# Pacing of the final expert-output gathers on the Pool queue, with a small scratch buffer added to the hand-laid SBUF map

A Trainium2 kernel in raw Bass, reviewed for correctness before it was run.

## The reference

~~~python
import numpy as np
import jax
import jax.numpy as jnp
def _softmax(x, axis=-1):
    return jax.nn.softmax(x, axis=axis)
def _gelu(x):
    return jax.nn.gelu(x, approximate=True)
def _silu(x):
    return jax.nn.silu(x)
def _sigmoid(x):
    return jax.nn.sigmoid(x)
def _layernorm(x, axis=-1, eps=1e-05):
    m = jnp.mean(x, axis=axis, keepdims=True)
    v = jnp.var(x, axis=axis, keepdims=True)
    return (x - m) / jnp.sqrt(v + eps)
def _scatter_add(tgt, idx, src, axis=0):
    return tgt.at[idx].add(src)
def _segment_sum(src, seg, n):
    return jax.ops.segment_sum(src, seg, n)
kernel_name = 'mk_seq_postln_d2_jaxref_r4_d4237e'
def setup_inputs(seed: int=0):
    np.random.seed(seed)
    _w = jnp.asarray
    def _L0_attn_setup():
        import jax, jax.numpy as jnp
        import numpy as np
        import math
        B, N, D, H, G = (4, 512, 256, 16, 512)
        HD = D // H
        MAX_SEQ = 512
        STRIDE = (G - 1) / max(MAX_SEQ - 1, 1)
        def _forward(x, Wqkvg, bqkvg, wave_frequency, wave_damping, wave_phase, field_coupling, Wout, bout):
            b, n, d = x.shape
            qkvg = x @ Wqkvg.T + bqkvg
            q, k, v, gate_raw = jnp.split(qkvg, 4, axis=-1)
            to_heads = lambda t: t.reshape(b, n, H, HD).transpose(0, 2, 1, 3)
            q, k, v = (to_heads(q), to_heads(k), to_heads(v))
            seq_pos = jnp.arange(n, dtype=jnp.float32)
            field_pos = jnp.clip(seq_pos * STRIDE, 0.0, G - 2)
            idx_lo = jnp.clip(field_pos.astype(jnp.int32), 0, G - 2)
            idx_hi = idx_lo + 1
            frac = jnp.clip(field_pos - idx_lo.astype(jnp.float32), 0.0, 1.0)
            w_lo = (1.0 - frac)[None, None, :, None]
            w_hi = frac[None, None, :, None]
            q_feat = jax.nn.elu(q) + 1.0
            k_feat = jax.nn.elu(k) + 1.0
            deposit = k_feat * v
            field = jnp.zeros((b, H, G, HD), deposit.dtype)
            field = field.at[:, :, idx_lo, :].add(deposit * w_lo)
            field = field.at[:, :, idx_hi, :].add(deposit * w_hi)
            t = jnp.arange(G, dtype=jnp.float32)
            alpha = jax.nn.softplus(wave_damping)[:, None]
            omega = wave_frequency[:, None]
            phi = wave_phase[:, None]
            kernels = jnp.exp(-alpha * t[None, :]) * jnp.cos(omega * t[None, :] + phi)
            kernels = kernels / jnp.clip(jnp.sum(jnp.abs(kernels), axis=1, keepdims=True), 1e-08)
            kernel_fft = jnp.fft.rfft(kernels, n=2 * G, axis=-1)
            field_fft = jnp.fft.rfft(field, n=2 * G, axis=2)
            convolved = jnp.fft.irfft(field_fft * kernel_fft[None, :, :, None], n=2 * G, axis=2)[:, :, :G, :]
            coupling = jax.nn.softmax(field_coupling, axis=-1)
            field_c = jnp.einsum('ij,bjgd->bigd', coupling, convolved)
            gathered = field_c[:, :, idx_lo, :] * w_lo + field_c[:, :, idx_hi, :] * w_hi
            wave_output = q_feat * gathered
            gate = jax.nn.sigmoid(gate_raw).reshape(b, n, H, HD).transpose(0, 2, 1, 3)
            output = (wave_output * gate).transpose(0, 2, 1, 3).reshape(b, n, d)
            return output @ Wout.T + bout
        key = jax.random.key(seed)
        ks = jax.random.split(key, 5)
        x = jax.random.normal(ks[0], (B, N, D), jnp.float32)
        Wqkvg = jax.random.normal(ks[1], (4 * D, D), jnp.float32) * 0.02
        Wqkvg = Wqkvg.at[3 * D:].set(0.0)
        bqkvg = jnp.concatenate([jnp.zeros(3 * D, jnp.float32), jnp.full((D,), 2.0, jnp.float32)])
        wave_frequency = jnp.linspace(0.3, 4.0, H, dtype=jnp.float32)
        wave_damping = jnp.linspace(-3.0, 0.5, H, dtype=jnp.float32)
        wave_phase = jnp.linspace(0.0, math.pi, H, dtype=jnp.float32)
        field_coupling = jnp.eye(H, dtype=jnp.float32) + jax.random.normal(ks[2], (H, H), jnp.float32) * 0.01
        Wout = jax.random.normal(ks[3], (D, D), jnp.float32) * 0.02
        bout = jnp.zeros(D, jnp.float32)
        return dict(x=x, Wqkvg=Wqkvg, bqkvg=bqkvg, wave_frequency=wave_frequency, wave_damping=wave_damping, wave_phase=wave_phase, field_coupling=field_coupling, Wout=Wout, bout=bout)
    _L0_attn_in = _L0_attn_setup()
    def _L0_ffn_setup():
        import jax, jax.numpy as jnp
        import numpy as np
        BLOCK = 16
        _GRID = jnp.array([0.0, 0.5, 1.0, 1.5, 2.0, 3.0, 4.0, 6.0], dtype=jnp.float32)
        _MID = jnp.array([0.25, 0.75, 1.25, 1.75, 2.5, 3.5, 5.0], dtype=jnp.float32)
        def fp4_quant_dequant(x):
            shape = x.shape
            xb = x.reshape(shape[:-1] + (shape[-1] // BLOCK, BLOCK))
            scale = jnp.max(jnp.abs(xb), axis=-1, keepdims=True) / 6.0
            scale = jnp.maximum(scale, jnp.float32(1e-12))
            xn = xb / scale
            idx = jnp.searchsorted(_MID, jnp.abs(xn))
            q = _GRID[idx] * jnp.sign(xn) * scale
            return q.reshape(shape)
        def fp4_linear(x, w):
            xq = fp4_quant_dequant(x)
            wq = fp4_quant_dequant(w)
            return jnp.einsum('bsk,nk->bsn', xq, wq)
        key = jax.random.key(seed)
        k1, k2, k3, k4 = jax.random.split(key, 4)
        H, I = (256, 704)
        x = jax.random.normal(k1, (4, 1024, H), dtype=jnp.float32)
        w_gate = jax.random.normal(k2, (I, H), dtype=jnp.float32) * 0.02
        w_up = jax.random.normal(k3, (I, H), dtype=jnp.float32) * 0.02
        w_down = jax.random.normal(k4, (H, I), dtype=jnp.float32) * 0.02
        return {'x': x, 'w_gate': w_gate, 'w_up': w_up, 'w_down': w_down}
    _L0_ffn_in = _L0_ffn_setup()
    def _L1_attn_setup():
        import jax, jax.numpy as jnp
        import numpy as np
        B, N, DIM_IN, DIM_INNER, DIM_OUT, WINDOW = (4, 1024, 256, 256, 256, 128)
        key = jax.random.key(seed)
        k1, k2, k3, k4 = jax.random.split(key, 4)
        x = jax.random.normal(k1, (B, N, DIM_IN), dtype=jnp.float32)
        w_qkv = jax.random.normal(k2, (DIM_IN, 3 * DIM_INNER), dtype=jnp.float32) / np.sqrt(DIM_IN)
        w_out = jax.random.normal(k3, (DIM_INNER, DIM_OUT), dtype=jnp.float32) / np.sqrt(DIM_INNER)
        b_out = jax.random.normal(k4, (DIM_OUT,), dtype=jnp.float32) * 0.01
        return {'x': x, 'w_qkv': w_qkv, 'w_out': w_out, 'b_out': b_out}
    _L1_attn_in = _L1_attn_setup()
    def _L1_ffn_setup():
        import jax, jax.numpy as jnp
        import numpy as np
        TOP_K = 2
        EPS = 1e-20
        key = jax.random.key(seed)
        ks = jax.random.split(key, 8)
        B, S, H, E, D = (4, 512, 256, 8, 512)
        s = 0.02
        return {'x': jax.random.normal(ks[0], (B, S, H), dtype=jnp.float32), 'Wr': jax.random.normal(ks[1], (H, E), dtype=jnp.float32) * s, 'Wg': jax.random.normal(ks[2], (E, H, D), dtype=jnp.float32) * s, 'Wu': jax.random.normal(ks[3], (E, H, D), dtype=jnp.float32) * s, 'Wd': jax.random.normal(ks[4], (E, D, H), dtype=jnp.float32) * s, 'Sg': jax.random.normal(ks[5], (H, D), dtype=jnp.float32) * s, 'Su': jax.random.normal(ks[6], (H, D), dtype=jnp.float32) * s, 'Sd': jax.random.normal(ks[7], (D, H), dtype=jnp.float32) * s}
    _L1_ffn_in = _L1_ffn_setup()
    _d = {'L0_attn_x': _L0_attn_in['x'], 'L0_attn_Wqkvg': _L0_attn_in['Wqkvg'], 'L0_attn_bqkvg': _L0_attn_in['bqkvg'], 'L0_attn_wave_frequency': _L0_attn_in['wave_frequency'], 'L0_attn_wave_damping': _L0_attn_in['wave_damping'], 'L0_attn_wave_phase': _L0_attn_in['wave_phase'], 'L0_attn_field_coupling': _L0_attn_in['field_coupling'], 'L0_attn_Wout': _L0_attn_in['Wout'], 'L0_attn_bout': _L0_attn_in['bout'], 'L0_ffn_w_gate': _L0_ffn_in['w_gate'], 'L0_ffn_w_up': _L0_ffn_in['w_up'], 'L0_ffn_w_down': _L0_ffn_in['w_down'], 'L1_attn_w_qkv': _L1_attn_in['w_qkv'], 'L1_attn_w_out': _L1_attn_in['w_out'], 'L1_attn_b_out': _L1_attn_in['b_out'], 'L1_ffn_Wr': _L1_ffn_in['Wr'], 'L1_ffn_Wg': _L1_ffn_in['Wg'], 'L1_ffn_Wu': _L1_ffn_in['Wu'], 'L1_ffn_Wd': _L1_ffn_in['Wd'], 'L1_ffn_Sg': _L1_ffn_in['Sg'], 'L1_ffn_Su': _L1_ffn_in['Su'], 'L1_ffn_Sd': _L1_ffn_in['Sd']}
    _x0 = _d['L0_attn_x']
    _d['L0_attn_x'] = jax.random.normal(jax.random.fold_in(jax.random.key(seed), 1), (4, 1024, 256), dtype=_x0.dtype)
    del _x0
    return _d
def reference(L0_attn_x, L0_attn_Wqkvg, L0_attn_bqkvg, L0_attn_wave_frequency, L0_attn_wave_damping, L0_attn_wave_phase, L0_attn_field_coupling, L0_attn_Wout, L0_attn_bout, L0_ffn_w_gate, L0_ffn_w_up, L0_ffn_w_down, L1_attn_w_qkv, L1_attn_w_out, L1_attn_b_out, L1_ffn_Wr, L1_ffn_Wg, L1_ffn_Wu, L1_ffn_Wd, L1_ffn_Sg, L1_ffn_Su, L1_ffn_Sd):
    def _L0_attn_ref(x, Wqkvg, bqkvg, wave_frequency, wave_damping, wave_phase, field_coupling, Wout, bout):
        import jax, jax.numpy as jnp
        import numpy as np
        import math
        B, N, D, H, G = (4, 512, 256, 16, 512)
        HD = D // H
        MAX_SEQ = 512
        STRIDE = (G - 1) / max(MAX_SEQ - 1, 1)
        def _forward(x, Wqkvg, bqkvg, wave_frequency, wave_damping, wave_phase, field_coupling, Wout, bout):
            b, n, d = x.shape
            qkvg = x @ Wqkvg.T + bqkvg
            q, k, v, gate_raw = jnp.split(qkvg, 4, axis=-1)
            to_heads = lambda t: t.reshape(b, n, H, HD).transpose(0, 2, 1, 3)
            q, k, v = (to_heads(q), to_heads(k), to_heads(v))
            seq_pos = jnp.arange(n, dtype=jnp.float32)
            field_pos = jnp.clip(seq_pos * STRIDE, 0.0, G - 2)
            idx_lo = jnp.clip(field_pos.astype(jnp.int32), 0, G - 2)
            idx_hi = idx_lo + 1
            frac = jnp.clip(field_pos - idx_lo.astype(jnp.float32), 0.0, 1.0)
            w_lo = (1.0 - frac)[None, None, :, None]
            w_hi = frac[None, None, :, None]
            q_feat = jax.nn.elu(q) + 1.0
            k_feat = jax.nn.elu(k) + 1.0
            deposit = k_feat * v
            field = jnp.zeros((b, H, G, HD), deposit.dtype)
            field = field.at[:, :, idx_lo, :].add(deposit * w_lo)
            field = field.at[:, :, idx_hi, :].add(deposit * w_hi)
            t = jnp.arange(G, dtype=jnp.float32)
            alpha = jax.nn.softplus(wave_damping)[:, None]
            omega = wave_frequency[:, None]
            phi = wave_phase[:, None]
            kernels = jnp.exp(-alpha * t[None, :]) * jnp.cos(omega * t[None, :] + phi)
            kernels = kernels / jnp.clip(jnp.sum(jnp.abs(kernels), axis=1, keepdims=True), 1e-08)
            kernel_fft = jnp.fft.rfft(kernels, n=2 * G, axis=-1)
            field_fft = jnp.fft.rfft(field, n=2 * G, axis=2)
            convolved = jnp.fft.irfft(field_fft * kernel_fft[None, :, :, None], n=2 * G, axis=2)[:, :, :G, :]
            coupling = jax.nn.softmax(field_coupling, axis=-1)
            field_c = jnp.einsum('ij,bjgd->bigd', coupling, convolved)
            gathered = field_c[:, :, idx_lo, :] * w_lo + field_c[:, :, idx_hi, :] * w_hi
            wave_output = q_feat * gathered
            gate = jax.nn.sigmoid(gate_raw).reshape(b, n, H, HD).transpose(0, 2, 1, 3)
            output = (wave_output * gate).transpose(0, 2, 1, 3).reshape(b, n, d)
            return output @ Wout.T + bout
        return _forward(x, Wqkvg, bqkvg, wave_frequency, wave_damping, wave_phase, field_coupling, Wout, bout)
    def _L0_ffn_ref(x, w_gate, w_up, w_down):
        import jax, jax.numpy as jnp
        import numpy as np
        BLOCK = 16
        _GRID = jnp.array([0.0, 0.5, 1.0, 1.5, 2.0, 3.0, 4.0, 6.0], dtype=jnp.float32)
        _MID = jnp.array([0.25, 0.75, 1.25, 1.75, 2.5, 3.5, 5.0], dtype=jnp.float32)
        def fp4_quant_dequant(x):
            shape = x.shape
            xb = x.reshape(shape[:-1] + (shape[-1] // BLOCK, BLOCK))
            scale = jnp.max(jnp.abs(xb), axis=-1, keepdims=True) / 6.0
            scale = jnp.maximum(scale, jnp.float32(1e-12))
            xn = xb / scale
            idx = jnp.searchsorted(_MID, jnp.abs(xn))
            q = _GRID[idx] * jnp.sign(xn) * scale
            return q.reshape(shape)
        def fp4_linear(x, w):
            xq = fp4_quant_dequant(x)
            wq = fp4_quant_dequant(w)
            return jnp.einsum('bsk,nk->bsn', xq, wq)
        gate = fp4_linear(x, w_gate)
        y = fp4_linear(x, w_up)
        h = jax.nn.silu(gate) * y
        return fp4_linear(h, w_down)
    def _L1_attn_ref(x, w_qkv, w_out, b_out):
        import jax, jax.numpy as jnp
        import numpy as np
        B, N, DIM_IN, DIM_INNER, DIM_OUT, WINDOW = (4, 1024, 256, 256, 256, 128)
        b, n, _ = x.shape
        w = WINDOW
        scale = DIM_INNER ** (-0.5)
        qkv = jnp.einsum('bnd,de->bne', x, w_qkv)
        q, k, v = jnp.split(qkv, 3, axis=-1)
        nw = n // w
        win = lambda t: t.reshape(b, nw, w, DIM_INNER)
        q, k, v = (win(q), win(k), win(v))
        kp = jnp.pad(k, ((0, 0), (1, 0), (0, 0), (0, 0)))
        k2 = jnp.concatenate([kp[:, :-1], kp[:, 1:]], axis=2)
        v2 = k2
        sim = jnp.einsum('bwid,bwjd->bwij', q, k2) * scale
        i, j = (w, 2 * w)
        mask = jnp.triu(jnp.ones((i, j), dtype=bool), j - i + 1)
        mask_value = -jnp.finfo(sim.dtype).max
        sim = jnp.where(mask[None, None], mask_value, sim)
        attn = jax.nn.softmax(sim, axis=-1)
        out = jnp.einsum('bwij,bwjd->bwid', attn, v2)
        out = out.reshape(b, n, DIM_INNER)[:, :n]
        return jnp.einsum('bnd,de->bne', out, w_out) + b_out
    def _L1_ffn_ref(x, Wr, Wg, Wu, Wd, Sg, Su, Sd):
        import jax, jax.numpy as jnp
        import numpy as np
        TOP_K = 2
        EPS = 1e-20
        B, S, H = x.shape
        T = B * S
        xt = x.reshape(T, H)
        scores = jax.nn.softmax(xt @ Wr, axis=-1)
        topk_w, topk_idx = jax.lax.top_k(scores, TOP_K)
        topk_w = topk_w / (topk_w.sum(axis=-1, keepdims=True) + EPS)
        g = jax.nn.silu(jnp.einsum('th,ehd->etd', xt, Wg))
        u = jnp.einsum('th,ehd->etd', xt, Wu)
        out_all = jnp.einsum('etd,edh->eth', g * u, Wd)
        tok = jnp.arange(T)[:, None]
        gathered = out_all[topk_idx, tok, :]
        out = jnp.sum(gathered * topk_w[..., None], axis=1).reshape(B, S, H)
        shared = jax.nn.silu(x @ Sg) * (x @ Su) @ Sd
        return out + shared
    x = L0_attn_x
    x = _layernorm(x + _L0_attn_ref(x, L0_attn_Wqkvg, L0_attn_bqkvg, L0_attn_wave_frequency, L0_attn_wave_damping, L0_attn_wave_phase, L0_attn_field_coupling, L0_attn_Wout, L0_attn_bout), axis=-1)
    x = _layernorm(x + _L0_ffn_ref(x, L0_ffn_w_gate, L0_ffn_w_up, L0_ffn_w_down), axis=-1)
    x = _layernorm(x + _L1_attn_ref(x, L1_attn_w_qkv, L1_attn_w_out, L1_attn_b_out), axis=-1)
    x = _layernorm(x + _L1_ffn_ref(x, L1_ffn_Wr, L1_ffn_Wg, L1_ffn_Wu, L1_ffn_Wd, L1_ffn_Sg, L1_ffn_Su, L1_ffn_Sd), axis=-1)
    return x
_drawn_inputs = setup_inputs
def setup_inputs(seed=0):
    import zlib
    import numpy as np
    out = dict(_drawn_inputs(seed))
    spreads = {'L0_attn_bout': (0.0, 0.1)}
    factors = {'L1_attn_b_out': 6.247,
     'L1_ffn_Wr': 3.867,
     'L1_ffn_Wg': 3.368,
     'L1_ffn_Wu': 3.339,
     'L1_ffn_Wd': 3.336,
     'L1_ffn_Sg': 3.046,
     'L1_ffn_Su': 3.006,
     'L1_ffn_Sd': 3.026}
    for name, (base, spread) in spreads.items():
        noise = np.random.default_rng([zlib.crc32(name.encode()), seed]).standard_normal(out[name].shape)
        drawn = base * np.exp(spread * noise) if base else spread * noise
        out[name] = jnp.asarray(drawn.astype(out[name].dtype))
    for name, factor in factors.items():
        out[name] = (out[name] * factor).astype(out[name].dtype)
    return out
~~~

## The kernel before

This version passed the check below.

Parts that the change does not touch are left out, as marked.

~~~python
import concourse.bass as bass
from concourse import mybir
from contextlib import ExitStack
F32 = mybir.dt.float32
F32R = mybir.dt.float32r
BF16, F16 = mybir.dt.bfloat16, mybir.dt.float16
U32, U16 = mybir.dt.uint32, mybir.dt.uint16
ALU = mybir.AluOpType
ACT = mybir.ActivationFunctionType
AX = mybir.AxisListType
P = 128
B, N, D = 4, 1024, 256
T = B * N
NT = T // P
TB = N // P
KD = D // P
NCH = T // 512
CH = 512
HEADS, G = 16, 512
HD = D // HEADS
LAST = G - 2
EPS = 1e-5
SCALE = D ** -0.5
TWO_PI = 6.2831850
ROUND = 12582912.0
C_ID, C_IOTA, C_CAUSAL, C_CHAN = 0, 128, 640, 896
C_HALF = 912
C_EPS = 920
C_TRI, C_ONE, C_DOWN = 928, 1056, 1184
C_TOKEN = 1192
C_END = 1224
FF = 704
FFP = 768
FT = FFP // P
E = 8
EH = 512
EW = 2 * KD * EH + EH // P * D
SLOT = 2 * EW
NE = 2 * NT + E - 1
TOKEN_0 = T // 2
DIRECT = 6
GROUPS = ((DIRECT, 8),) + tuple((i, min(i + 4, NE)) for i in range(8, NE, 4))
STAGES = 6
PARTS = 2 * (2 * KD * EH + EH // P * D) // (2 * D)
SLOTS = 3
AHEAD = 2
RX = 6
ORDER = ((0, 1, 6, 7, 4, 5, 2, 3), (4, 5, 2, 3, 0, 1, 6, 7))
COLUMN = (0, 1, 6, 7, 2, 3, 4, 5)
FEATURE = ((1, 5, 3), (3, 5, 1))
NP = NT // 2
EARLY_AT = 76 * 1024
TOP = 133 * 1024
BLK = 16
BELOW_ONE = 1 - 2.0 ** -24
MAGIC = 1.0625 * 2.0 ** 22
XB, HB = 2 * D // BLK, 2 * FF // BLK
# ... lines 58 to 64 left out
def build(nc, cst, xT, x, wqkvgT, wave_cols, bias_cols, coupling_rows, woutT, bout, wgu_rows, wd_rows, wqk_T, wo_rows, bo, wr, experts, out):
    ctx = ExitStack()
    with ctx:
        place = {"at": 0, "top": 0}
        def sb(name, shape, dt=F32):
            size = 2 if dt in (BF16, F16) else 4
            for s in shape[1:]:
                size *= s
            t = nc.alloc_sbuf_tensor_at(name, shape, dt, offset=base + place["at"])
            place["at"] += (size + 31) // 32 * 32
            place["top"] = max(place["top"], place["at"])
            return t
        def sem(name):
            return ctx.enter_context(nc.semaphore(name))
        arena = ctx.enter_context(nc.sbuf_tensor("arena", [P, 206 * 1024 // 4], F32))
        base = nc.sbuf_base - 206 * 1024
        PS = ctx.enter_context(nc.psum_tensor("PS", [P, 8, 512], F32))
        X = sb("X", [P, NT, D])
        C = sb("C", [P, C_END])
        ident = C[:, C_ID:C_ID + P]
        st6 = sb("st6", [P, 8, 6])
        mv = sb("mv", [P, 8, 2])
        rstd = sb("rstd", [P, 8])
        zrow = sb("zrow", [P, D])
        kept = place["at"]
        XS = nc.dram_tensor("tokens_by_expert", [NE * P, D], F32).ap()
        XD = nc.dram_tensor("tokens", [T, D], F32).ap()
        XTD = nc.dram_tensor("tokens_transposed", [NCH, P, KD, CH], F32).ap()
        YS = nc.dram_tensor("expert_outputs", [NE * P, D], F32).ap()
        ld_b2 = sem("ld_b2")
        WQh, WQl = sb("WQh", [P, KD, 4 * D], F32R), sb("WQl", [P, KD, 4 * D], F32R)
        xraw = sb("xraw", [P, 2, KD, CH])
        xh, xl = sb("xh", [P, 2, KD, CH], F32R), sb("xl", [P, 2, KD, CH], F32R)
        eq, rq, eg, ek, rk = (sb(n, [P, 2, CH]) for n in ("eq", "rq", "eg", "ek", "rk"))
        qf, kf = sb("qf", [P, 2, CH]), sb("kf", [P, 2, CH])
        features_end = place["at"]
        MC = sb("MC", [P, KD, D])
        place["at"] += 3 * 4 * KD * D
        QG = sb("QG", [P, KD, 2, N])
        DEP = sb("DEP", [P, KD, CH])
        dsum = sb("dsum", [P, KD, 2])
        cosA, sinA, cosB, sinB = (sb(n, [P, KD, CH]) for n in ("cosA", "sinA", "cosB", "sinB"))
        F1, F2, S1, S2 = (sb(n, [P, KD, CH]) for n in ("F1", "F2", "S1", "S2"))
        Y = sb("Y", [P, KD, CH])
        place["at"] += 4 * KD * CH
        gcol = sb("gcol", [P, KD])
        wave_at = place["at"] + 4 * KD * N
        Wv = sb("Wv", [P, 2, KD, N])
        place["at"] += 4 * KD * N
        wc = sb("wc", [P, 3, KD])
        bc = sb("bc", [P, 8])
        nbc = sb("nbc", [P, 2])
        ob, obr = sb("ob", [2, D]), sb("obr", [2, 2, D], F32R)
        onr = sb("onr", [2, P], F32R)
        nmr = sb("nmr", [P, 8])
        sm = sb("sm", [P, 24, KD])
        cpl, cpe = sb("cpl", [P, KD, HEADS]), sb("cpe", [P, KD, HEADS])
        cs = sb("cs", [P, 4, KD])
        wraw = nc.alloc_sbuf_tensor_at("wraw", [P, KD, 4 * D], F32, offset=base + wave_at)
        woraw = sb("woraw", [P, KD, D])
        place["at"] = kept + 32 * 1024
        WGh, WGl = sb("WGh", [P, 2 * KD, FFP], F32R), sb("WGl", [P, 2 * KD, FFP], F32R)
        bx, bm = sb("bx", [P, 2, 2 * D]), sb("bm", [P, 2, 2 * D], BF16)
        bq = sb("bq", [P, 2 * D])
        assert place["at"] <= features_end
        WD = sb("WD", [P, FT, D])
        place["at"] += 4 * FT * D
        hx, hm = sb("hx", [P, 2, 2 * FF]), sb("hm", [P, 2, 2 * FF], BF16)
        qsc, qinv = sb("qsc", [P, 2, XB + HB]), sb("qinv", [P, XB + HB])
        hq = sb("hq", [P, 2, 2, FFP])
        bxh, bxl = sb("bxh", [P, 2, 2, KD, P], F32R), sb("bxl", [P, 2, 2, KD, P], F32R)
        bmv, brs, bnm = sb("bmv", [P, 2, 2, 2]), sb("brs", [P, 2, 2]), sb("bnm", [P, 2, 2])
        hv = sb("hv", [P, 2, FF])
        ffn_end = place["at"]
        place["at"] = kept
        wrow = sb("wrow", [P, 3, 2 * FFP])
        wsc, winv = sb("wsc", [P, 2, 2 * FFP // BLK]), sb("winv", [P, 2 * FFP // BLK])
        wq1 = [sb("wq1_0", [P, 2 * FFP])]
        wq2 = sb("wq2", [P, 2, 2 * FFP], BF16)
        assert place["at"] <= kept + 32 * 1024
        place["at"] = kept + 32 * 1024 + 4 * 2 * FFP
        wq1.append(sb("wq1_1", [P, 2 * FFP]))
        place["at"] = kept
        hs = sb("hs", [P, 2, FF])
        assert place["at"] <= kept + 4 * 4 * FFP
        place["at"] = ffn_end
        htf = sb("htf", [P, 2, FT, P])
        (ld_b, q_scaled, q_sized, q_grid, wq_b, wt, wt_hi, wt_lo, xq_n, xq_m, xq_a, xq_b, xt, xt_hi, xt_lo, gu, hs_done, hq_b, ht, ht_hi,
         down, b_sum, b_mv, b_rs, b_ln, up_) = (sem("b_" + n) for n in (
            "ld", "q_scaled", "q_sized", "q_grid", "wq_b", "wt", "wt_hi", "wt_lo", "xq_n", "xq_m", "xq_a", "xq_b", "xt", "xt_hi", "xt_lo",
            "gu", "hs_done", "hq_b", "ht", "ht_hi", "down", "sum", "mv", "rs", "ln", "up"))
        assert place["at"] <= kept + TOP
        place["at"] = kept + TOP
        rx = sb("rx", [P, RX, KD, CH])
        place["at"] = kept + TOP + 8 * 1024
        cw = sb("cw", [P, 3, KD, D])
        cwh, cwl = sb("cwh", [P, 3, KD, D], F32R), sb("cwl", [P, 3, KD, D], F32R)
        QKh, QKl = sb("QKh", [P, 2, KD, D], F32R), sb("QKl", [P, 2, KD, D], F32R)
        ob2 = sb("ob2", [P, D])
        place["at"] = kept
        XTh, XTl = sb("XTh", [P, 2, KD, P + CH], F32R), sb("XTl", [P, 2, KD, P + CH], F32R)
        YTh, YTl = sb("YTh", [P, 2, KD, CH], F32R), sb("YTl", [P, 2, KD, CH], F32R)
        Zh, Zl = sb("Zh", [P, 2, 5, D], F32R), sb("Zl", [P, 2, 5, D], F32R)
        cmv, crs, cnm = sb("cmv", [P, 2, 4, 2]), sb("crs", [P, 2, 4]), sb("cnm", [P, 2, 4])
        sc = sb("sc", [P, 4, D])
        sneg, ssum, sinv = (sb(n, [P, 4]) for n in ("sneg", "ssum", "sinv"))
        PTh, PTl = sb("PTh", [P, 4, D], F32R), sb("PTl", [P, 4, D], F32R)
        assert place["at"] <= kept + EARLY_AT
        (c_ld, c_whi, c_wlo, c_wp, c_whi2, c_wlo2, c_xt, c_xhi, c_xlo, c_y, c_yhi, c_ylo, c_z, c_zhi, c_zlo, c_sim, c_max,
         c_exp, c_pt, c_phi, c_plo, c_pv, c_res, c_bias, c_mv, c_rs, c_ln) = (sem("c_" + n) for n in (
            "ld", "whi", "wlo", "wp", "whi2", "wlo2", "xt", "xhi", "xlo", "y", "yhi", "ylo", "z", "zhi", "zlo", "sim", "max",
            "exp", "pt", "phi", "plo", "pv", "res", "bias", "mv", "rs", "ln"))
        place["at"] = kept + EARLY_AT
        place["at"] += 4 * SLOT
        SWh, SWl = sb("SWh", [P, EW], F32R), sb("SWl", [P, EW], F32R)
        shared_raw = nc.alloc_sbuf_tensor_at("shared_raw", [P, EW], F32, offset=base + place["at"] - 4 * EW)
        wrr = sb("wrr", [P, KD, P])
        pos = sb("pos", [P, 2, NT], mybir.dt.int32)
        token_of = sb("token_of", [P, NE], mybir.dt.int32)
        freed = sb("freed", [P, 4])
        gate = sb("gate", [P, 2, NT])
        of_tile = sb("of_tile", [P, NE + 1], mybir.dt.int32)
        cum_tiles = sb("cum_tiles", [P, E], mybir.dt.int32)
        xe = sb("xe", [P, 2, D])
        ye = sb("ye", [P, 2, D])
        assert place["at"] <= kept + TOP
        Hh, Hl = sb("Hh", [P, 4, CH], F32R), sb("Hl", [P, 4, CH], F32R)
        gs, hb = sb("gs", [P, 2, EH]), sb("hb", [P, 2, EH])
        wide_down = nc.alloc_sbuf_tensor_at("wide_down", [P, EH // P * D], F32, offset=base + place["at"] + 4 * 1024)
        inner = [nc.alloc_sbuf_tensor_at(f"inner{c}", [P, 4, CH], F32, offset=base + place["at"] - 8 * 1024 * (3 - c)) for c in range(AHEAD)]
        heh, hel = sb("heh", [P, 2, 4, P], F32R), sb("hel", [P, 2, 4, P], F32R)
        place["at"] = kept
        in_tile = sb("in_tile", [P, NT, 2, NE + 1], F16)
        inc_ = sb("inc_", [P, NT, E])
        tri, ones = sb("tri", [P, P], F32R), sb("ones", [P, P], F32R)
        rt = [sb(f"rt{i}", [P, NT]) for i in range(6)]
        r8 = [sb(f"r8{i}", [P, E]) for i in range(5)]
        assert place["at"] <= kept + 12 * 1024
        place["at"] = kept + TOP + 30112
        oh2, slot, tot, tmp = (sb(n, [P, NT, E]) for n in ("oh2", "slot", "tot", "tmp"))
        ohr = sb("ohr", [P, NT * E], F32R)
        place["at"] = kept + TOP + 30112
        xd = sb("xd", [P, DIRECT - 2, D])
        place["at"] = kept
        even_rows = sb("even_rows", [P, 2, 4, D])
        xeh, xel = sb("xeh", [P, 2, KD, P], F32R), sb("xel", [P, 2, KD, P], F32R)
        DTh, DTl = sb("DTh", [P, 2, KD, CH], F32R), sb("DTl", [P, 2, KD, CH], F32R)
        slot_at = place["at"]
        EWs = sb("EWs", [P, SLOTS * SLOT], F32R)
        raw_of = [nc.alloc_sbuf_tensor_at(f"raw_of{n}", [P, EW], F32, offset=base + slot_at + 4 * (n * SLOT + EW)) for n in range(SLOTS)]
        hi_of, lo_of = ([EWs[:, n * SLOT + i * EW:n * SLOT + (i + 1) * EW] for n in range(SLOTS)] for i in range(2))
        place["at"] = slot_at - 8 * 1024 - 16 * 1024 - 4 * 1024
        late_rows = sb("late_rows", [P, KD, CH])
        place["at"] = slot_at + 4 * SLOT
        in_row = sb("in_row", [P, NT, 2, P], F16)
        posf, tilef = sb("posf", [P, NT, 2]), sb("tilef", [P, NT, 2])
        tile_of, row_of = sb("tile_of", [P, NT, 2, 2], F16), sb("row_of", [P, NT, 2, 2], F16)
        bigt = sb("bigt", [P, NE + 1, E])
        past, third = sb("past", [P, NE + 1]), sb("third", [P, NE + 1])
        columns = sb("columns", [P, P], F16)
        sco, oh1 = sb("sco", [P, NT, E]), sb("oh1", [P, NT, E])
        tokens = sb("tokens", [P, NT, 4], F16)
        assert place["at"] <= slot_at + 8 * SLOT
        place["at"] = slot_at
        gathered = [sb(f"gathered{c}", [P, 2, 4, D]) for c in range(NCH)]
        mv4 = sb("mv4", [P, NCH, 4, 2])
        rstd4, nmr4 = sb("rstd4", [P, NCH, 4]), sb("nmr4", [P, NCH, 4])
        d_rt, d_rx = sem("d_rt"), sem("d_rx")
        (d_ld, d_xhi, d_xlo, d_lg, d_max, d_exp, d_oh, d_pre, d_raw, d_shi, d_slo, d_gu, d_si,
         d_hb, d_hhi, d_hlo, d_dn, d_add, d_xe0, d_xe1, e_t, e_xhi, e_xlo, e_gu, e_si, e_hb, e_ht, e_hhi, e_hlo, e_dn, e_y,
         e_st0, e_st1, w_ready, d_mv, d_rs, d_ln) = (sem("d_" + n) for n in (
            "ld", "xhi", "xlo", "lg", "max", "exp", "oh", "pre", "raw", "shi", "slo", "gu", "si",
            "hb", "hhi", "hlo", "dn", "add", "xe0", "xe1", "et", "exhi", "exlo", "egu", "esi", "ehb", "eht", "ehhi", "ehlo",
            "edn", "ey", "est0", "est1", "wready", "mv", "rs", "ln"))
        d_gr = [sem("d_gathered" + str(i)) for i in range(NCH)]
        x_kept, d_tile, d_row, d_table, d_token_of, d_stage0, d_stage1, d_rows, d_row0, d_row1, d_last = (
            sem("d_" + n) for n in ("x_kept", "tile", "row", "table", "token_of", "stage0", "stage1", "rows", "row0", "row1", "last"))
        d_stage = (d_stage0, d_stage1)
        stages = [even_rows[:, i] for i in range(2)]
        stages += [t[:, 2 * i:2 * i + 2].rearrange("p a (b d) -> p (a b) d", d=D).bitcast(F32) for t in (Hh, Hl) for i in range(2)]
        d_xe, e_st = (d_xe0, d_xe1), (e_st0, e_st1)
        d_raw2 = sem("d_raw_on")
        xt_kept, d_lx, p_dev, high_part = (sem("d_" + n) for n in ("xt_kept", "lx", "p_dev", "high_part"))
        (ld_c, ld_wq, ld_wc, ld_x, ld_wo, ld_cp, ld_x0, ld_x1, s_out) = (
            sem(n) for n in ("ld_c", "ld_wq", "ld_wc", "ld_x", "ld_wo", "ld_cp", "ld_x0", "ld_x1", "s_out"))
        ld_xc = (ld_x0, ld_x1)
        (wq_hi, wq_lo, x_hi, x_lo, proj, act_q, dve_a, dve_v, act_s, dve_s, turns_done, pe_s) = (
            sem(n) for n in ("wq_hi", "wq_lo", "x_hi", "x_lo", "proj", "act_q", "dve_a", "dve_v",
                             "act_s", "dve_s", "turns_done", "pe_s"))
        (mix_set, kernel_set, mix_scaled, y_sum, coup, wave0, w_tail, oproj, ob_rows, ln_sum, ln_done) = (
            sem(n) for n in ("mix_set", "kernel_set", "mix_scaled", "y_sum", "coup", "wave0", "w_tail",
                             "oproj", "ob_rows", "ln_sum", "ln_done"))
        mv_done, rs_done, act_g, act_k = sem("mv_done"), sem("rs_done"), sem("act_g"), sem("act_k")
        weights = []
        for g in range(6):
            hi, lo = ((WGh[:, g], WGl[:, g]) if g < 4 else
                      (WD[:, 3 * (g - 4):3 * (g - 3)].rearrange("p a c -> p (a c)"), None))
            bank = (0, 6)[g % 2] if g < 4 else 5
            weights.append((hi, lo, PS[:, bank:bank + 2].rearrange("p a c -> p (a c)")[:, 0:FFP]))
        PHASE = (11, 20, 21, 23)
        TABLES = tuple(zip((cosA, sinA, cosB, sinB), (F1, F2, S1, S2)))
        block = ctx.enter_context(nc.Block())
        @block.sync
        def _(sp):
            sp.dma_start(wraw[:], wqkvgT).then_inc(ld_wq, 16)
            for h in range(2):
                sp.dma_start(xraw[:, h], xT[:, :, h * CH:(h + 1) * CH]).then_inc(ld_xc[h], 16)
            sp.dma_start(woraw[:], woutT).then_inc(ld_wo, 16)
            sp.dma_start(ob[:], bout.partition_broadcast(2)).then_inc(ld_wo, 16)
            sp.dma_start(X[:], x).then_inc(ld_x, 16)
            with sp.Fori(1, B) as b:
                for h in range(2):
                    sp.wait_ge(x_hi, 2 * b + h - 1)
                    sp.wait_ge(x_lo, 2 * b + h - 1)
                    sp.dma_start(xraw[:, h], xT[:, :, bass.ds((2 * b + h) * CH, CH)]).then_inc(ld_xc[h], 16)
            sp.wait_ge(proj, 8 * 2 * B)
            sp.dma_start(wrow[:, 0], wgu_rows[:, 0]).then_inc(ld_b, 16)
            sp.dma_start(wrow[:, 1], wgu_rows[:, 1]).then_inc(ld_b2, 16)
            sp.dma_start(wrow[:, 2], wd_rows).then_inc(ld_b2, 16)
            sp.wait_ge(ln_done, B)
            sp.dma_start(cw[:, 0:2], wqk_T).then_inc(c_ld, 16)
            sp.dma_start(cw[:, 2], wo_rows).then_inc(c_ld, 16)
            sp.dma_start(ob2[:], bo.partition_broadcast(P)).then_inc(c_ld, 16)
            sp.wait_ge(b_ln, NP)
            sp.dma_start(shared_raw[:], experts[E]).then_inc(d_raw, 16)
            sp.dma_start(wrr[:], wr).then_inc(d_ld, 16)
            sp.dma_start(raw_of[2][:], experts[0]).then_inc(d_raw, 16)
            def rows_kept(c):
                sp.wait_ge(c_ln, c + 1)
                sp.dma_start(XD.rearrange("(n p) d -> p n d", p=P)[:, bass.ds(4 * c, 4)], X[:, bass.ds(4 * c, 4)]).then_inc(x_kept, 16)
            def transposed_kept(c):
                sp.wait_ge(d_rx, c + 1)
                sp.dma_start(XTD[c], rx[:, c % RX]).then_inc(xt_kept, 16)
            with sp.Fori(0, NCH - 1) as c:
                rows_kept(c)
            sp.wait_ge(d_lg, 1)
            sp.dma_start(raw_of[0][:], experts[1]).then_inc(d_raw, 16)
            transposed_kept(2)
            transposed_kept(3)
            rows_kept(NCH - 1)
            sp.dma_start(wide_down[:], experts[E][:, 2 * KD * EH:]).then_inc(d_ld, 16)
# ... lines 306 to 646 left out
        def _(pool):
            pool.memset(zrow[:], 0.0)
            def split_low(b, h):
                pool.wait_ge(x_hi, 2 * b + h + 1)
# ... lines 651 to 662 left out
            def inverse_deviation(b):
                pool.wait_ge(mv_done, b + 1)
                wait(pool, ln_done, b)
                pool.tensor_tensor(rstd[:], mv[:, :, 1], C[:, C_EPS:C_EPS + TB], ALU.add)
                pool.tensor_tensor(nmr[:], zrow[:, 0:TB], mv[:, :, 0], ALU.subtract)
                pool.drain()
                pool.tensor_tensor(rstd[:], rstd[:], C[:, C_HALF:C_HALF + TB], ALU.pow)
# ... lines 670 to 704 left out
            def deviation(v, par):
                pool.wait_ge(b_mv, v + 1)
                wait(pool, b_ln, v - 1)
                pool.tensor_tensor(brs[:, par], bmv[:, par, :, 1], C[:, C_EPS:C_EPS + 2], ALU.add)
                pool.tensor_tensor(bnm[:, par], zrow[:, 0:2], bmv[:, par, :, 0], ALU.subtract)
                pool.drain()
                pool.tensor_tensor(brs[:, par], brs[:, par], C[:, C_HALF:C_HALF + 2], ALU.pow)
# ... lines 712 to 716 left out
                if live(u, 3, NP + 3):
                    deviation(u - 3, 1 - par)
                if live(u, 1, NP + 1):
                    h_grid(u - 1, 1 - par)
            step(-1, 1)
            dequantise_weights(2)
            for u in range(4):
                step(u, u % 2)
            with pool.Fori(2, NP // 2 - 1) as r:
                step(2 * r, 0)
                step(2 * r + 1, 1)
            for u in range(NP - 2, NP + 1):
                step(u, u % 2)
            pool.wait_ge(c_ld, 48)
            def add_bias(c, h):
                pool.wait_ge(c_xt, c + 1)
                rows = X[:, bass.ds(4 * c, 4)]
                pool.tensor_tensor(rows, rows, ob2[:, :].unsqueeze(1).to_broadcast([P, 4, D]), ALU.add).then_inc(c_bias, 1)
            def deviation2(c, h):
                pool.wait_ge(c_mv, c + 1)
                wait(pool, c_ln, c - 1)
                pool.tensor_tensor(crs[:, h], cmv[:, h, :, 1], C[:, C_EPS:C_EPS + 4], ALU.add)
                pool.tensor_tensor(cnm[:, h], zrow[:, 0:4], cmv[:, h, :, 0], ALU.subtract)
                pool.drain()
                pool.tensor_tensor(crs[:, h], crs[:, h], C[:, C_HALF:C_HALF + 4], ALU.pow)
                pool.drain()
                pool.tensor_tensor(cnm[:, h], cnm[:, h], crs[:, h], ALU.mult).then_inc(c_rs, 1)
            def step_chunk(c, h):
                if live(c, -2, NCH - 2):
                    add_bias(c + 2, h)
                if live(c, 1, NCH + 1):
                    deviation2(c - 1, 1 - h)
            pool.wait_ge(up_, NT)
            pool.memset(XTh[:, 0, :, 0:P].bitcast(F32), 0.0)
            pool.memset(XTl[:, 0, :, 0:P].bitcast(F32), 0.0).then_inc(c_bias, 1)
            add_bias(0, 0)
            step(NP + 1, 1)
            add_bias(1, 1)
            step(NP + 2, 0)
            step_chunk(0, 0)
            step_chunk(1, 1)
            with pool.Fori(1, B - 1) as b:
                for h in range(2):
                    step_chunk(2 * b + h, h)
            for c in range(NCH - 2, NCH + 1):
                step_chunk(c, c % 2)
            def split_expert(e):
                n = (e + 2) % SLOTS
                hi, lo, raw = (t.rearrange("p (n d) -> p n d", d=D) for t in (hi_of[n], lo_of[n], raw_of[n][:]))
                pool.tensor_tensor(hi, raw, zrow[:, :].unsqueeze(1).to_broadcast([P, EW // D, D]), ALU.add)
                pool.drain()
                pool.tensor_tensor(lo, raw, hi.bitcast(F32), ALU.subtract).then_inc(w_ready, 1)
            def split_part(e, n):
                place_, half, cols = (e + 2) % SLOTS, n % 2, slice(n // 2 * 2 * D, (n // 2 + 1) * 2 * D)
                hi, lo, raw = (t[:, cols].rearrange("p (n d) -> p n d", d=D) for t in (hi_of[place_], lo_of[place_], raw_of[place_]))
                if half == 0:
                    pool.tensor_tensor(hi, raw, zrow[:, :].unsqueeze(1).to_broadcast([P, 2, D]), ALU.add).then_inc(high_part, 1)
                else:
                    pool.wait_ge(high_part, PARTS // 2 * (e - 2) + n // 2 + 1)
                    last_ = pool.tensor_tensor(lo, raw, hi.bitcast(F32), ALU.subtract)
                    if n == PARTS - 1:
                        last_.then_inc(w_ready, 1)
            def fetch(out_, i, done):
                pool.indirect_dma_start(out=out_, out_offset=None, in_=XD,
                                        in_offset=bass.IndirectOffsetOnAxis(ap=token_of[:, i:i + 1], axis=0)).then_inc(done, 16)
            def keep(g):
                first, end = GROUPS[g]
                pool.wait_ge(d_stage[g % 2], 16 * sum(GROUPS[n][1] - GROUPS[n][0] for n in range(g % 2, g + 1, 2)))
                wait(pool, d_rows, 16 * g)
                pool.dma_start(XS[first * P:end * P].rearrange("(n p) d -> p n d", p=P), stages[g % STAGES][:, 0:end - first]).then_inc(d_rows, 16)
            def gather_tokens(first, end, split=None, part=0, every_=2):
                for g in range(first, end):
                    if g >= STAGES:
                        pool.wait_ge(d_rows, 16 * (g - STAGES + 1))
                    for n, i in enumerate(range(*GROUPS[g])):
                        fetch(stages[g % STAGES][:, n], i, d_stage[g % 2])
                        if split is not None and n % every_ == every_ - 1:
                            split_part(split, part)
                            part += 1
                    if g > 0:
                        keep(g - 1)
            def load_expert(e):
                if e >= SLOTS:
                    used = pool.value_load(cum_tiles[0:1, e - SLOTS:e - SLOTS + 1], min_val=1, max_val=NE)
                    pool.wait_ge(e_dn, used)
                    pool.tensor_tensor(freed[:], zrow[:, 0:4], zrow[:, 0:4], ALU.add)
                pool.dma_start(raw_of[(e + 2) % SLOTS][:], experts[e]).then_inc(d_raw2, 16)
            def loaded(e):
                pool.wait_ge(d_raw2, 16 * (e - 1))
                split_expert(e)
            pool.wait_ge(x_kept, 16 * NCH)
            pool.wait_ge(d_token_of, 1)
            for i in range(DIRECT):
                if i >= 2:
                    pool.wait_ge((d_row0, d_row1)[i % 2], 16 * (i // 2))
                fetch(xe[:, i] if i < 2 else xd[:, i - 2], i, (d_row0, d_row1)[i % 2])
            load_expert(2)
            gather_tokens(0, 2)
            pool.wait_ge(d_dn, 2 * AHEAD)
            pool.wait_ge(d_raw2, 16)
            gather_tokens(2, 8, split=2)
            gather_tokens(8, 9)
            load_expert(3)
            gather_tokens(9, 10)
            pool.wait_ge(d_raw2, 16 * 2)
            gather_tokens(10, 12, split=3, every_=1)
            gather_tokens(12, 14, split=3, part=8)
            gather_tokens(14, len(GROUPS))
            load_expert(4)
            keep(len(GROUPS) - 1)
            loaded(4)
            for e in range(5, E):
                load_expert(e)
                loaded(e)
            def gather(c):
                for t in range(4):
                    for j in range(2):
                        pool.indirect_dma_start(out=gathered[c][:, j, t], out_offset=None, in_=YS,
                                                in_offset=bass.IndirectOffsetOnAxis(ap=pos[:, j, 4 * c + t:4 * c + t + 1], axis=0)
                                                ).then_inc(d_gr[c], 16)
            def deviation4(n, first, end):
                pool.wait_ge(d_mv, end)
                chunks = slice(first, end)
                eps, half = (C[:, at:at + 4].unsqueeze(1).to_broadcast([P, end - first, 4]) for at in (C_EPS, C_HALF))
                zeros = zrow[:, 0:4].unsqueeze(1).to_broadcast([P, end - first, 4])
                pool.tensor_tensor(rstd4[:, chunks], mv4[:, chunks, :, 1], eps, ALU.add)
                pool.tensor_tensor(nmr4[:, chunks], zeros, mv4[:, chunks, :, 0], ALU.subtract).then_inc(p_dev, 1)
                pool.wait_ge(p_dev, 2 * n + 1)
                pool.tensor_tensor(rstd4[:, chunks], rstd4[:, chunks], half, ALU.pow).then_inc(p_dev, 1)
                pool.wait_ge(p_dev, 2 * n + 2)
                pool.tensor_tensor(nmr4[:, chunks], nmr4[:, chunks], rstd4[:, chunks], ALU.mult).then_inc(d_rs, end - first)
            pool.wait_ge(e_st0, 16 * ((NE + 1) // 2))
            pool.wait_ge(e_st1, 16 * (NE // 2))
            for c in range(NCH - 1):
                gather(c)
            deviation4(0, 0, 2)
            gather(NCH - 1)
            for n, (first, end) in enumerate(((2, 5), (5, 6), (6, 7), (7, 8))):
                deviation4(n + 1, first, end)
        @block.vector
        def _(dve):
            dve.wait_ge(ld_cp, 16)
            dve.tensor_reduce(cs[:, 0], cpl[:], AX.X, ALU.max, negate=True).then_inc(dve_s, 1)
            dve.wait_ge(ld_wc, 32)
            dve.tensor_scalar(sm[:, 6], wc[:, 0], 0.15915494309189535, None, ALU.mult)
            dve.tensor_scalar(sm[:, 7], wc[:, 2], 0.15915494309189535, None, ALU.mult)
            dve.tensor_scalar(nbc[:], bc[:, 6:8], 0.5, None, ALU.mult)
            dve.memset(sm[:, 14], 0.25)
            dve.memset(sm[:, 15], 0.0)
            dve.drain()
            dve.tensor_scalar(sm[:, 4].bitcast(U32), sm[:, 6].bitcast(U32), 0xFFFFF000, None, ALU.bitwise_and)
            dve.tensor_scalar(sm[:, 13], sm[:, 7], ROUND, ROUND, ALU.add, ALU.subtract)
            dve.drain()
            dve.tensor_tensor(sm[:, 5], sm[:, 6], sm[:, 4], ALU.subtract)
            dve.tensor_tensor(sm[:, 17], sm[:, 7], sm[:, 13], ALU.subtract)
            dve.drain()
            dve.tensor_scalar(sm[:, 16], sm[:, 17], 0.25, None, ALU.add)
            dve.drain()
            for i in range(4):
                dve.tensor_scalar(sm[:, PHASE[i]], sm[:, 14 + i], TWO_PI, None, ALU.mult)
            for k in range(KD):
                dve.wait_ge(wq_hi, k + 1)
                dve.tensor_tensor(WQl[:, k], wraw[:, k], WQh[:, k].bitcast(F32), ALU.subtract).then_inc(wq_lo, 1)
            dve.wait_ge(act_s, 2)
            dve.reciprocal(cs[:, 2], cs[:, 1]).then_inc(dve_s, 1)
            dve.wait_ge(ld_c, 16)
            iota = C[:, C_IOTA:C_IOTA + CH]
            for m in range(KD):
                dve.tensor_scalar(F1[:, m], iota, sm[:, 4, m:m + 1], None, ALU.mult)
                dve.tensor_scalar(F2[:, m], iota, sm[:, 5, m:m + 1], None, ALU.mult)
            dve.drain()
            dve.tensor_scalar(S1[:], F1[:], ROUND, ROUND, ALU.add, ALU.subtract)
            dve.tensor_scalar(S2[:], F2[:], ROUND, ROUND, ALU.add, ALU.subtract)
            dve.drain()
            dve.tensor_tensor(F1[:], F1[:], S1[:], ALU.subtract)
            dve.tensor_tensor(F2[:], F2[:], S2[:], ALU.subtract)
            dve.drain()
            dve.tensor_tensor(Wv[:, 0, :, 0:CH], F1[:], F2[:], ALU.add)
            dve.drain()
            for i, (table, turns) in enumerate(TABLES):
                for m in range(KD):
                    dve.tensor_scalar(turns[:, m], Wv[:, 0, m, 0:CH], sm[:, 14 + i, m:m + 1], ROUND, ALU.add, ALU.add)
                dve.drain()
                dve.scalar_tensor_tensor(turns[:, 0:KD], turns[:, 0:KD], ROUND, Wv[:, 0, :, 0:CH], ALU.subtract, ALU.subtract).then_inc(turns_done, 1)
            dve.wait_ge(ld_wo, 32)
            dve.tensor_copy(onr[:], C[0:2, C_ONE:C_ONE + P])
            dve.tensor_copy(obr[:, 1], ob[:])
            dve.drain()
            dve.tensor_tensor(obr[:, 0], ob[:], obr[:, 1].bitcast(F32), ALU.subtract)
            dve.drain()
            dve.tensor_copy(obr[0:1, 0], ob[0:1, :]).then_inc(ob_rows, 1)
            def queries(c):
                for m in range(KD):
                    dve.wait_ge(act_q, KD * c + m + 1)
                    dve.scalar_tensor_tensor(qf[:, m], eq[:, m], 1.0, rq[:, m], ALU.min, ALU.add).then_inc(dve_a, 1)
            def keys(c):
                for m in range(KD):
                    dve.wait_ge(act_k, KD * c + m + 1)
                    dve.scalar_tensor_tensor(kf[:, m], ek[:, m], 1.0, rk[:, m], ALU.min, ALU.add).then_inc(dve_a, 1)
            def half(b, par, h):
                c = 2 * b + h
                tok = slice(h * CH, (h + 1) * CH)
                if h == 0:
                    queries(c)
                    keys(c)
                else:
                    keys(c)
                    queries(c)
                dve.drain()
                for m in range(KD):
                    dve.wait_ge(act_g, KD * c + m + 1)
                    dve.scalar_tensor_tensor(QG[:, m, par, tok], eg[:, m], 1.0, qf[:, m], ALU.add, ALU.mult).then_inc(dve_a, 1)
                for m in range(KD):
                    dve.wait_ge(proj, 8 * c + ORDER[h].index(6 + m) + 1)
                    if h == 0:
                        dve.scalar_tensor_tensor(DEP[:, m], PS[:, 6 + m], bc[:, 4 + m:5 + m], kf[:, m],
                                                 ALU.add, ALU.mult).then_inc(dve_v, 1)
                    else:
                        dve.scalar_tensor_tensor(kf[:, m], PS[:, 6 + m], bc[:, 4 + m:5 + m], kf[:, m],
                                                 ALU.add, ALU.mult, accum_out=dsum[:, m, 0:1]).then_inc(dve_v, 1)
                dve.drain()
            half(0, 0, 0)
            dve.wait_ge(act_s, 3)
            dve.tensor_scalar(sm[:, 9], sm[:, 1], 1.0, -1.0, ALU.add, ALU.add)
            dve.tensor_scalar(sm[:, 18], sm[:, 2], 1.0, None, ALU.add)
            dve.tensor_tensor(sm[:, 19], sm[:, 3], sm[:, 1], ALU.mult)
            dve.tensor_scalar(sm[:, 22], wc[:, 1], 0.0, None, ALU.max)
            dve.drain()
            dve.tensor_scalar(sm[:, 10], sm[:, 9], 0.0, None, ALU.is_equal)
            dve.reciprocal(sm[:, 18], sm[:, 18])
            dve.drain()
            dve.tensor_tensor(sm[:, 9], sm[:, 9], sm[:, 10], ALU.add)
            dve.tensor_tensor(sm[:, 10], sm[:, 10], sm[:, 1], ALU.mult)
            dve.drain()
            dve.reciprocal(sm[:, 9], sm[:, 9])
            dve.tensor_tensor(sm[:, 22], sm[:, 22], sm[:, 10], ALU.add)
            dve.drain()
            dve.tensor_tensor(sm[:, 19], sm[:, 19], sm[:, 9], ALU.mult)
            dve.drain()
            dve.tensor_tensor(sm[:, 8], sm[:, 22], sm[:, 19], ALU.add)
            dve.drain()
# ... lines 958 to 1852 left out
OUT_SHAPE = (P, NT, D)
# ... lines 1854 to 1902 left out
def kernel(**inputs):
# ... lines 1904 to 1908 left out
    args = [nc.dram_tensor(name, a.shape, mybir.dt.from_np(a.dtype), kind="ExternalInput").ap() for name, a in arrays.items()]
    y = nc.dram_tensor("y", OUT_SHAPE, F32, kind="ExternalOutput").ap()
# ... lines 1911 to 1914 left out
~~~

## The change

The last stage gathers each token's two expert outputs from `YS` with 64 indirect DMAs issued from Pool, back to back within each chunk. The change puts a short Pool addition of zeros after each one, so that the gathers are issued at a steadier pace. The addition writes a scratch buffer, `pause`, with one 64-column half per choice `j`. The buffer sits beside `freed` in the long-lived part of the arena, and nothing reads it.

~~~diff
--- before.py
+++ after.py
@@ -181,8 +181,9 @@
         wrr = sb("wrr", [P, KD, P])
         pos = sb("pos", [P, 2, NT], mybir.dt.int32)
         token_of = sb("token_of", [P, NE], mybir.dt.int32)
         freed = sb("freed", [P, 4])
+        pause = sb("pause", [P, 2, 64])
         gate = sb("gate", [P, 2, NT])
         of_tile = sb("of_tile", [P, NE + 1], mybir.dt.int32)
         cum_tiles = sb("cum_tiles", [P, E], mybir.dt.int32)
         xe = sb("xe", [P, 2, D])
@@ -833,8 +834,9 @@
                     for j in range(2):
                         pool.indirect_dma_start(out=gathered[c][:, j, t], out_offset=None, in_=YS,
                                                 in_offset=bass.IndirectOffsetOnAxis(ap=pos[:, j, 4 * c + t:4 * c + t + 1], axis=0)
                                                 ).then_inc(d_gr[c], 16)
+                        pool.tensor_tensor(pause[:, j], zrow[:, 0:64], zrow[:, 0:64], ALU.add)
             def deviation4(n, first, end):
                 pool.wait_ge(d_mv, end)
                 chunks = slice(first, end)
                 eps, half = (C[:, at:at + 4].unsqueeze(1).to_broadcast([P, end - first, 4]) for at in (C_EPS, C_HALF))
~~~

## The check

The check is the build for the chip, then a run in the instruction-level simulator with its race detector on. The run must end, and the outputs must be finite and agree with the reference within bounds. The ways it can end:

A. it passes
B. a data race: two accesses to the same memory (SBUF, PSUM or DRAM) that nothing orders, a PSUM bank conflict among them
C. a semaphore race: a wait that different increments can meet, or an increment or clear that is not ordered with a wait and can change what the wait sees
D. deadlock or hang: instructions wait on each other for ever, whether the build finds the cycle, the simulator stops, or the run times out
E. NaN or inf turns up in an output or on the way
F. wrong values: finite, but they differ from the reference by more than the check allows
G. a read of memory that was never written or still holds another tile's data, or an access out of bounds
H. the build refuses the kernel: no space, an operand or instruction that the hardware rules do not allow, or a check of the builder such as low-precision accumulation
I. the chip stops the program with an error

## The review, before the run

The edit does two things. It adds 64 Pool instructions, and it moves every `sb` allocation after `freed` up by 512 bytes until `place["at"]` is next reset.

**New instructions.** `pool.tensor_tensor(pause[:, j], zrow[:, 0:64], zrow[:, 0:64], ALU.add)` reads `zrow`, written once at the start. It carries no semaphore, so `d_gr[c]` still receives 8 × 16 = 128. Shapes and dtypes match. Repeated writes of one half have no reader, and each Q7 core rewrites only its own partitions in order. They carry a small doubt as unguarded same-engine writes.

**Layout, in bytes from `kept`.** `EARLY_AT` plus `4 * SLOT` gives 102400.
- `SWh` and `SWl` end at 126976, `wrr` at 128000, `pos` at 128256, `token_of` at 128544, `freed` at 128576.
- `pause` now ends at 129088, `gate` at 129344, `of_tile` at 129632, `cum_tiles` at 129664, `xe` at 131712, `ye` at 133760.
- The assert against `TOP` = 136192 holds.
- `Hh` and `Hl` end at 150144, `gs` and `hb` at 158336, `heh` at 162432, `hel` at 166528.
- `wide_down` starts 4 KiB after `hb`, so it spans 162432 to 166528.

**Against the `rx` ring** (136192 to 160768, 4096 per slot). `inner[0]` still touches slots 0 and 1. `inner[1]` still touches 1 to 3, `gs` 3 and 4, `hb` 4 and 5, `heh` slot 5. The set of shared slots is unchanged, so the existing waits still cover them.

**Against the fixed placements.** `place["at"] = kept + TOP + 30112` is an absolute address, 166304, and it did not move. It is used for `oh2, slot, tot, tmp`, for `ohr`, and for `xd`. Before the edit `hel` and `wide_down` ended at 166016, leaving 288 bytes clear. Now they end at 166528, 224 bytes past that start, and no assert compares the two.

The shared bytes on every partition are:
- `wide_down`: the last 56 floats, columns 200 to 255 of the last block of `Sd`;
- `oh2`: tiles 0 to 6, all eight experts;
- `xd[:, 0, 0:56]`: tokens of expert tile 2;
- `hel[:, 1, 3, 72:128]`.

**Are these live together?** `sp.dma_start(wide_down[:], experts[E][:, 2 * KD * EH:]).then_inc(d_ld, 16)` follows only the waits for the last layernormed rows and the kept transposes. SP waits for nothing from the routing that fills and reads `oh2`, beyond `d_lg` reaching 1. The names `inner` and `AHEAD` suggest that the first shared-expert chunks run from raw weights while the Vector engine routes, so `oh2` is busy while `wide_down` is loaded or read. That routing code is not shown.

The Pool queue shows a second case. `fetch(xe[:, i] if i < 2 else xd[:, i - 2], i, (d_row0, d_row1)[i % 2])` writes `xd[:, 0]` after waits on `x_kept`, `d_token_of` and `d_row0`. The wait on the shared down product, `pool.wait_ge(d_dn, 2 * AHEAD)`, comes only after these fetches and `gather_tokens(0, 2)`. A DMA may thus write the tail of `wide_down` while it is still an operand. The old addresses were disjoint, so no wait was needed.

`hel` for odd expert tiles may also meet `xd[:, 0]`, depending on hidden pipeline order.

**Consequences.** Left to run, this would corrupt one-hots of the first seven tiles or the last columns of `Sd`, giving finite wrong values. The race detector should report the unordered accesses first. Deliberate aliasing through `alloc_sbuf_tensor_at` is used everywhere, so the build is unlikely to object. The highest shifted end is still inside the arena.

**Other checks.** `gathered`, `mv4`, `rstd4` and `nmr4` end at 94720, clear of `pause`. No wait count changes, so a hang is not expected.

The least trusted place is the fixed `kept + TOP + 30112` against the shifted ends of `wide_down` and `hel`.

A 6%, B 81%, C 1%, D 1%, E 2%, F 6%, G 1%, H 2%, I 0%.

Forecast: B

## The result

The version read memory that it had not written, or went out of bounds.

~~~text
RuntimeError: Attempt to read data for sbuf tensor wide_down_159 (id: 117) accessed memory that's potentially conflicting with
  - oh2_179 (line 73, 
~~~

## The repair

A later version passed the same check. Against the failing version:

~~~diff
--- before.py
+++ after.py
@@ -176,19 +176,18 @@
             "exp", "pt", "phi", "plo", "pv", "res", "bias", "mv", "rs", "ln"))
         place["at"] = kept + EARLY_AT
         place["at"] += 4 * SLOT
         SWh, SWl = sb("SWh", [P, EW], F32R), sb("SWl", [P, EW], F32R)
         shared_raw = nc.alloc_sbuf_tensor_at("shared_raw", [P, EW], F32, offset=base + place["at"] - 4 * EW)
         wrr = sb("wrr", [P, KD, P])
         pos = sb("pos", [P, 2, NT], mybir.dt.int32)
         token_of = sb("token_of", [P, NE], mybir.dt.int32)
         freed = sb("freed", [P, 4])
-        pause = sb("pause", [P, 2, 64])
         gate = sb("gate", [P, 2, NT])
         of_tile = sb("of_tile", [P, NE + 1], mybir.dt.int32)
         cum_tiles = sb("cum_tiles", [P, E], mybir.dt.int32)
         xe = sb("xe", [P, 2, D])
         ye = sb("ye", [P, 2, D])
         assert place["at"] <= kept + TOP
         Hh, Hl = sb("Hh", [P, 4, CH], F32R), sb("Hl", [P, 4, CH], F32R)
         gs, hb = sb("gs", [P, 2, EH]), sb("hb", [P, 2, EH])
         wide_down = nc.alloc_sbuf_tensor_at("wide_down", [P, EH // P * D], F32, offset=base + place["at"] + 4 * 1024)
@@ -224,18 +223,19 @@
         past, third = sb("past", [P, NE + 1]), sb("third", [P, NE + 1])
         columns = sb("columns", [P, P], F16)
         sco, oh1 = sb("sco", [P, NT, E]), sb("oh1", [P, NT, E])
         tokens = sb("tokens", [P, NT, 4], F16)
         assert place["at"] <= slot_at + 8 * SLOT
         place["at"] = slot_at
         gathered = [sb(f"gathered{c}", [P, 2, 4, D]) for c in range(NCH)]
         mv4 = sb("mv4", [P, NCH, 4, 2])
         rstd4, nmr4 = sb("rstd4", [P, NCH, 4]), sb("nmr4", [P, NCH, 4])
+        pause = sb("pause", [P, NT, 2, 28])
         d_rt, d_rx = sem("d_rt"), sem("d_rx")
         (d_ld, d_xhi, d_xlo, d_lg, d_max, d_exp, d_oh, d_pre, d_raw, d_shi, d_slo, d_gu, d_si,
          d_hb, d_hhi, d_hlo, d_dn, d_add, d_xe0, d_xe1, e_t, e_xhi, e_xlo, e_gu, e_si, e_hb, e_ht, e_hhi, e_hlo, e_dn, e_y,
          e_st0, e_st1, w_ready, d_mv, d_rs, d_ln) = (sem("d_" + n) for n in (
             "ld", "xhi", "xlo", "lg", "max", "exp", "oh", "pre", "raw", "shi", "slo", "gu", "si",
             "hb", "hhi", "hlo", "dn", "add", "xe0", "xe1", "et", "exhi", "exlo", "egu", "esi", "ehb", "eht", "ehhi", "ehlo",
             "edn", "ey", "est0", "est1", "wready", "mv", "rs", "ln"))
         d_gr = [sem("d_gathered" + str(i)) for i in range(NCH)]
         x_kept, d_tile, d_row, d_table, d_token_of, d_stage0, d_stage1, d_rows, d_row0, d_row1, d_last = (
@@ -829,19 +829,19 @@
             for e in range(5, E):
                 load_expert(e)
                 loaded(e)
             def gather(c):
                 for t in range(4):
                     for j in range(2):
                         pool.indirect_dma_start(out=gathered[c][:, j, t], out_offset=None, in_=YS,
                                                 in_offset=bass.IndirectOffsetOnAxis(ap=pos[:, j, 4 * c + t:4 * c + t + 1], axis=0)
                                                 ).then_inc(d_gr[c], 16)
-                        pool.tensor_tensor(pause[:, j], zrow[:, 0:64], zrow[:, 0:64], ALU.add)
+                        pool.tensor_tensor(pause[:, 4 * c + t, j], zrow[:, 0:28], zrow[:, 0:28], ALU.add)
             def deviation4(n, first, end):
                 pool.wait_ge(d_mv, end)
                 chunks = slice(first, end)
                 eps, half = (C[:, at:at + 4].unsqueeze(1).to_broadcast([P, end - first, 4]) for at in (C_EPS, C_HALF))
                 zeros = zrow[:, 0:4].unsqueeze(1).to_broadcast([P, end - first, 4])
                 pool.tensor_tensor(rstd4[:, chunks], mv4[:, chunks, :, 1], eps, ALU.add)
                 pool.tensor_tensor(nmr4[:, chunks], zeros, mv4[:, chunks, :, 0], ALU.subtract).then_inc(p_dev, 1)
                 pool.wait_ge(p_dev, 2 * n + 1)
                 pool.tensor_tensor(rstd4[:, chunks], rstd4[:, chunks], half, ALU.pow).then_inc(p_dev, 1)
~~~

## Which parts matter

Each of these was run through the same check:

- only the part of the repair at lines 233 to 233 (from `d_rt, d_rx = sem("d_rt"), sem("d_rx")`) of the failing version: was refused by the build ("AssertionError: tensor_tensor free size mismatch: AP[0] has 56 elements per partition, AP[1] has 64 elements per partition /   line 1914, in kernel: build(nc, *args, y) /   line 648, in build: @block.gpsimd")
- only the part of the repair at lines 838 to 838 (from `pool.tensor_tensor(pause[:, j], zrow[:, 0:64], zrow[:, 0:64], ALU.add)`) of the failing version: was refused by the build ("AssertionError: tensor_tensor free size mismatch: AP[0] has 1 elements per partition, AP[1] has 28 elements per partition /   line 1913, in kernel: build(nc, *args, y) /   line 647, in build: @block.gpsimd")
- the repair without its part at lines 185 to 185 (from `pause = sb("pause", [P, 2, 64])`) of the failing version: read memory that it had not written, or went out of bounds, as before
- the repair without its part at lines 838 to 838 (from `pool.tensor_tensor(pause[:, j], zrow[:, 0:64], zrow[:, 0:64], ALU.add)`) of the failing version: was refused by the build ("AssertionError: tensor_tensor free size mismatch: AP[0] has 56 elements per partition, AP[1] has 64 elements per partition /   line 1913, in kernel: build(nc, *args, y) /   line 647, in build: @block.gpsimd")

## Why

The fault is one allocation line, `pause = sb("pause", [P, 2, 64])`. It matters for its place in the address map, not for what is written to it.

`sb` hands out addresses from the running counter `place["at"]`. The new tensor takes 2 × 64 × 4 = 512 bytes per partition, so everything allocated after it moves up by 512 until the counter is next reset. In bytes from `kept`, `hb` now ends at 158336. `wide_down` is laid at that point plus `4 * 1024`, so it covers 162432 to 166528; `hel` ends at the same address.

Later the counter is set to the absolute value `place["at"] = kept + TOP + 30112`, which is 136192 + 30112 = 166304. `oh2` begins there and takes 1024 bytes. Before the edit `wide_down` ended at 166016, 288 bytes below `oh2`. Now its last 224 bytes, 56 floats on every partition, are also the first 56 floats of `oh2`. `assert place["at"] <= kept + TOP` comes earlier in the list and still holds, with 133760 against 136192. None of the asserts shown compares the two addresses.

The tool named this pair: a read of `wide_down` met bytes "potentially conflicting with" `oh2`. By counting from `def build` at line 65, the "line 73" in the message is the `nc.alloc_sbuf_tensor_at` call inside `sb`. It therefore gives where `oh2` was allocated, not the instruction that wrote it.

The cure is the deletion of line 185. The runs of parts show it: with the rest of the repair applied and line 185 kept, the check failed as before. In that variant the name `pause` is rebound to the new tensor, so no instruction touches the old one. That displacement is the one difference from the passing version, and the added Pool additions, present in both, are not the cause. Deleting the line puts `wide_down` back at 161920 to 166016, so the overlap is gone rather than hidden.

The other two parts keep the pacing working without the old tensor. The new `pause` follows `nmr4`: 94720 plus 32 × 2 × 28 × 4 = 7168 gives 101888, below `SWh` at 102400. It shifts no tensor shown. It lies in the third slot of `EWs`, and the gathers are issued after the waits on `e_st0` and `e_st1`. The edited instruction at line 838 fits the new shape. Either part without its partner was refused for a size mismatch (56 against 64, or 1 against 28), which says nothing about the fault. Deleting line 185 by itself would leave `pause` undefined; not run.

The evidence does not settle several points. The message is cut off, and the routing code and the readers of `wide_down` are left out. Which access to `oh2` came first, whether the accesses were also unordered, and whether `xd` or `hel` would have collided later all stay open. Nor do the runs show whether the separate slice per gather is needed: the old `[P, 2, 64]` shape at the new place was not run.

## On a chip

Probably yes, by the code's addresses: `wide_down` and `oh2` would share 224 bytes on each partition, so whichever was written second would spoil the other; if the other was still to be read, that leaves finite wrong values in the last 56 columns of the raw shared weights or in the one-hots of tiles 0 to 6. This rests on the printed layout; no run on a chip is shown, and the actual order of the accesses is not shown either.

## The review in hindsight

The review found the cause. It computed the end of `wide_down` at 166528 against the fixed 166304, gave the 224 bytes, and named `oh2` first among the tensors hit. The tool reported that same pair.

It chose the wrong letter, with B at 81% and G at 1%. The step that went wrong is "The race detector should report the unordered accesses first." It took for granted that the first check to notice two tensors on the same bytes would be the one for ordering. The simulator also refuses a read of bytes that belong to another tensor, and that check spoke first. The review weighed only the build's view of aliasing ("the build is unlikely to object"), which was correct as far as it went.

The code offered a hint. The file aliases the arena throughout and passed, so aliasing by itself is accepted. What was new here was an overlap where one tensor's data is read after the other may have taken the bytes. With the load of `wide_down` and the routing possibly in flight together, a read through the wrong owner was a plausible first report beside an unordered pair. G deserved a large share.

## What to carry to other kernels

In a hand-laid memory map that mixes a running counter with absolute offsets, a new allocation moves everything allocated after it until the counter is next set to a fixed address. Recompute the end of each moved tensor against every fixed offset above it, tensors placed past the counter included, even if nothing uses the new buffer. An assert at an earlier boundary does not cover later ones. When an overlap of live tensors is found, remember that a read of another tensor's bytes can be reported before any race.
